# Re-timing of the routing tail, second-list load, overflow check and expert weight loads in the mixture-of-experts loop

A Trainium2 kernel in raw Bass for eight cores, reviewed for correctness before it was run.

## The reference

~~~python
import numpy as np
import jax
import jax.numpy as jnp
def _softmax(x, axis=-1):
    return jax.nn.softmax(x, axis=axis)
def _gelu(x):
    return jax.nn.gelu(x, approximate=True)
def _silu(x):
    return jax.nn.silu(x)
def _sigmoid(x):
    return jax.nn.sigmoid(x)
def _layernorm(x, axis=-1, eps=1e-5):
    m = jnp.mean(x, axis=axis, keepdims=True)
    v = jnp.var(x, axis=axis, keepdims=True)
    return (x - m) / jnp.sqrt(v + eps)
def _scatter_add(tgt, idx, src, axis=0):
    return tgt.at[idx].add(src)
def _segment_sum(src, seg, n):
    return jax.ops.segment_sum(src, seg, n)
kernel_name = 'mk_adaln_d1_jaxref_1024_10375d'
def setup_inputs(seed: int = 0):
    np.random.seed(seed)
    _w = jnp.asarray
    def _L0_attn_setup():
        import jax, jax.numpy as jnp
        import numpy as np
        B, N, DIM = (4, 4096, 1024)
        HEADS, DFF, WIN = (16, 4096, 128)
        EPS = 1e-05
        def _layernorm(x, w, b):
            mu = jnp.mean(x, axis=-1, keepdims=True)
            var = jnp.mean(jnp.square(x - mu), axis=-1, keepdims=True)
            return (x - mu) * jax.lax.rsqrt(var + EPS) * w + b
        def _local_attention(q, k, v, window):
            Bq, h, n, d = q.shape
            nb = n // window
            scale = d ** (-0.5)
            q = q.reshape(Bq * h, nb, window, d) * scale
            k = k.reshape(Bq * h, nb, window, d)
            v = v.reshape(Bq * h, nb, window, d)
            def look_around(t):
                tp = jnp.pad(t, ((0, 0), (1, 1), (0, 0), (0, 0)))
                return jnp.concatenate([tp[:, :-2], tp[:, 1:-1], tp[:, 2:]], axis=2)
            kk = look_around(k)
            vv = look_around(v)
            idx = jnp.arange(n).reshape(nb, window)
            idx_p = jnp.pad(idx, ((1, 1), (0, 0)), constant_values=-1)
            kidx = jnp.concatenate([idx_p[:-2], idx_p[1:-1], idx_p[2:]], axis=1)
            valid = (kidx >= 0)[None, :, None, :]
            sim = jnp.einsum('bnid,bnjd->bnij', q, kk)
            neg = jnp.finfo(sim.dtype).min
            sim = jnp.where(valid, sim, neg)
            attn = jax.nn.softmax(sim, axis=-1)
            out = jnp.einsum('bnij,bnjd->bnid', attn, vv)
            return out.reshape(Bq, h, n, d)
        key = jax.random.key(seed)
        ks = jax.random.split(key, 8)
        w = lambda k, shape: jax.random.normal(k, shape, jnp.float32) * 0.02
        return {'x': jax.random.normal(ks[0], (B, N, DIM), jnp.float32), 'ln1_w': jnp.ones((DIM,), jnp.float32), 'ln1_b': jnp.zeros((DIM,), jnp.float32), 'qkv_w': w(ks[1], (3 * DIM, DIM)), 'qkv_b': jnp.zeros((3 * DIM,), jnp.float32), 'proj_w': w(ks[2], (DIM, DIM)), 'proj_b': jnp.zeros((DIM,), jnp.float32), 'ln2_w': jnp.ones((DIM,), jnp.float32), 'ln2_b': jnp.zeros((DIM,), jnp.float32), 'fc1_w': w(ks[3], (DFF, DIM)), 'fc1_b': jnp.zeros((DFF,), jnp.float32), 'fc2_w': w(ks[4], (DIM, DFF)), 'fc2_b': jnp.zeros((DIM,), jnp.float32)}
    _L0_attn_in = _L0_attn_setup()
    def _L0_ffn_setup():
        import jax, jax.numpy as jnp
        import numpy as np
        D_MODEL = 1024
        D_FF = 4096
        N_EXPERTS = 8
        D_EXPERT = D_FF // N_EXPERTS
        TOP_K = 2
        LB_WEIGHT = 0.01
        B, S = (4, 2048)
        def _top_k_softmax(logits, k):
            vals, _ = jax.lax.top_k(logits, k)
            thresh = vals[..., -1:]
            masked = jnp.where(logits >= thresh, logits, -jnp.inf)
            return jax.nn.softmax(masked, axis=-1)
        key = jax.random.key(seed)
        ks = jax.random.split(key, 8)
        x = jax.random.normal(ks[0], (B, S, D_MODEL), dtype=jnp.float32)
        w1 = jax.random.normal(ks[1], (N_EXPERTS, D_MODEL, D_EXPERT), dtype=jnp.float32) * (1.0 / np.sqrt(D_MODEL))
        b1 = jnp.zeros((N_EXPERTS, D_EXPERT), dtype=jnp.float32)
        w2 = jax.random.normal(ks[2], (N_EXPERTS, D_EXPERT, D_MODEL), dtype=jnp.float32) * (1.0 / np.sqrt(D_EXPERT))
        b2 = jnp.zeros((N_EXPERTS, D_MODEL), dtype=jnp.float32)
        centroids = jax.random.normal(ks[3], (N_EXPERTS, D_MODEL), dtype=jnp.float32) * 0.02
        w_route = jax.random.normal(ks[4], (N_EXPERTS, D_MODEL), dtype=jnp.float32) * (1.0 / np.sqrt(D_MODEL))
        return {'x': x, 'w1': w1, 'b1': b1, 'w2': w2, 'b2': b2, 'centroids': centroids, 'w_route': w_route}
    _L0_ffn_in = _L0_ffn_setup()
    _L0_c = _w((lambda *s: np.random.randn(*s).astype(np.float32) * 0.05)(4, 1024))
    _L0_wmod = _w((lambda *s: np.random.randn(*s).astype(np.float32) * 0.05)(1024, 6 * 1024) * (1024 ** -0.5))
    _d = {
        "L0_attn_x": _L0_attn_in["x"],
        "L0_attn_ln1_w": _L0_attn_in["ln1_w"],
        "L0_attn_ln1_b": _L0_attn_in["ln1_b"],
        "L0_attn_qkv_w": _L0_attn_in["qkv_w"],
        "L0_attn_qkv_b": _L0_attn_in["qkv_b"],
        "L0_attn_proj_w": _L0_attn_in["proj_w"],
        "L0_attn_proj_b": _L0_attn_in["proj_b"],
        "L0_attn_ln2_w": _L0_attn_in["ln2_w"],
        "L0_attn_ln2_b": _L0_attn_in["ln2_b"],
        "L0_attn_fc1_w": _L0_attn_in["fc1_w"],
        "L0_attn_fc1_b": _L0_attn_in["fc1_b"],
        "L0_attn_fc2_w": _L0_attn_in["fc2_w"],
        "L0_attn_fc2_b": _L0_attn_in["fc2_b"],
        "L0_ffn_w1": _L0_ffn_in["w1"],
        "L0_ffn_b1": _L0_ffn_in["b1"],
        "L0_ffn_w2": _L0_ffn_in["w2"],
        "L0_ffn_b2": _L0_ffn_in["b2"],
        "L0_ffn_centroids": _L0_ffn_in["centroids"],
        "L0_ffn_w_route": _L0_ffn_in["w_route"],
        "L0_c": _L0_c,
        "L0_wmod": _L0_wmod,
    }
    _x0 = _d["L0_attn_x"]
    _d["L0_attn_x"] = jax.random.normal(jax.random.fold_in(jax.random.key(seed), 1), (4, 4096, 1024), dtype=_x0.dtype)
    del _x0
    return _d
def reference(L0_attn_x, L0_attn_ln1_w, L0_attn_ln1_b, L0_attn_qkv_w, L0_attn_qkv_b, L0_attn_proj_w, L0_attn_proj_b, L0_attn_ln2_w, L0_attn_ln2_b, L0_attn_fc1_w, L0_attn_fc1_b, L0_attn_fc2_w, L0_attn_fc2_b, L0_ffn_w1, L0_ffn_b1, L0_ffn_w2, L0_ffn_b2, L0_ffn_centroids, L0_ffn_w_route, L0_c, L0_wmod):
    def _L0_attn_ref(x, ln1_w, ln1_b, qkv_w, qkv_b, proj_w, proj_b, ln2_w, ln2_b, fc1_w, fc1_b, fc2_w, fc2_b):
        import jax, jax.numpy as jnp
        import numpy as np
        B, N, DIM = (4, 4096, 1024)
        HEADS, DFF, WIN = (16, 4096, 128)
        EPS = 1e-05
        def _layernorm(x, w, b):
            mu = jnp.mean(x, axis=-1, keepdims=True)
            var = jnp.mean(jnp.square(x - mu), axis=-1, keepdims=True)
            return (x - mu) * jax.lax.rsqrt(var + EPS) * w + b
        def _local_attention(q, k, v, window):
            Bq, h, n, d = q.shape
            nb = n // window
            scale = d ** (-0.5)
            q = q.reshape(Bq * h, nb, window, d) * scale
            k = k.reshape(Bq * h, nb, window, d)
            v = v.reshape(Bq * h, nb, window, d)
            def look_around(t):
                tp = jnp.pad(t, ((0, 0), (1, 1), (0, 0), (0, 0)))
                return jnp.concatenate([tp[:, :-2], tp[:, 1:-1], tp[:, 2:]], axis=2)
            kk = look_around(k)
            vv = look_around(v)
            idx = jnp.arange(n).reshape(nb, window)
            idx_p = jnp.pad(idx, ((1, 1), (0, 0)), constant_values=-1)
            kidx = jnp.concatenate([idx_p[:-2], idx_p[1:-1], idx_p[2:]], axis=1)
            valid = (kidx >= 0)[None, :, None, :]
            sim = jnp.einsum('bnid,bnjd->bnij', q, kk)
            neg = jnp.finfo(sim.dtype).min
            sim = jnp.where(valid, sim, neg)
            attn = jax.nn.softmax(sim, axis=-1)
            out = jnp.einsum('bnij,bnjd->bnid', attn, vv)
            return out.reshape(Bq, h, n, d)
        Bx, n, C = x.shape
        h = HEADS
        hd = C // h
        x_norm = _layernorm(x, ln1_w, ln1_b)
        qkv = x_norm @ qkv_w.T + qkv_b
        qkv = qkv.reshape(Bx, n, 3, h, hd).transpose(2, 0, 3, 1, 4)
        q, k, v = (qkv[0], qkv[1], qkv[2])
        attn_out = _local_attention(q, k, v, WIN)
        attn_out = attn_out.transpose(0, 2, 1, 3).reshape(Bx, n, C)
        x = x + (attn_out @ proj_w.T + proj_b)
        y = _layernorm(x, ln2_w, ln2_b)
        y = jax.nn.gelu(y @ fc1_w.T + fc1_b, approximate=False)
        x = x + (y @ fc2_w.T + fc2_b)
        return x
    def _L0_ffn_ref(x, w1, b1, w2, b2, centroids, w_route):
        import jax, jax.numpy as jnp
        import numpy as np
        D_MODEL = 1024
        D_FF = 4096
        N_EXPERTS = 8
        D_EXPERT = D_FF // N_EXPERTS
        TOP_K = 2
        LB_WEIGHT = 0.01
        B, S = (4, 2048)
        def _top_k_softmax(logits, k):
            vals, _ = jax.lax.top_k(logits, k)
            thresh = vals[..., -1:]
            masked = jnp.where(logits >= thresh, logits, -jnp.inf)
            return jax.nn.softmax(masked, axis=-1)
        eps = 1e-12
        x_norm = x / jnp.maximum(jnp.linalg.norm(x, axis=-1, keepdims=True), eps)
        c_norm = centroids / jnp.maximum(jnp.linalg.norm(centroids, axis=-1, keepdims=True), eps)
        cos_scores = jnp.einsum('bsd,ed->bse', x_norm, c_norm)
        route_scores = jnp.einsum('bsd,ed->bse', x, w_route)
        logits = cos_scores + route_scores
        gates = _top_k_softmax(logits, TOP_K)
        h = jax.nn.gelu(jnp.einsum('bsd,edh->bseh', x, w1) + b1, approximate=False)
        expert_out = jnp.einsum('bseh,ehd->bsed', h, w2) + b2
        out = jnp.einsum('bse,bsed->bsd', gates, expert_out)
        return out
    x = L0_attn_x
    mod = (_silu(L0_c) @ L0_wmod).reshape(L0_c.shape[0], 6, 1, -1)
    sa, ca, ga, sb, cb, gb = (mod[:, 0], mod[:, 1], mod[:, 2], mod[:, 3], mod[:, 4], mod[:, 5])
    ga = (2 * (ga >= 0) - 1) * jnp.maximum(jnp.abs(ga), 0.25)
    gb = (2 * (gb >= 0) - 1) * jnp.maximum(jnp.abs(gb), 0.25)
    h = _layernorm(x, axis=-1) * (1 + ca) + sa
    x = x + ga * _L0_attn_ref(h, L0_attn_ln1_w, L0_attn_ln1_b, L0_attn_qkv_w, L0_attn_qkv_b, L0_attn_proj_w, L0_attn_proj_b, L0_attn_ln2_w, L0_attn_ln2_b, L0_attn_fc1_w, L0_attn_fc1_b, L0_attn_fc2_w, L0_attn_fc2_b)
    h = _layernorm(x, axis=-1) * (1 + cb) + sb
    x = x + gb * _L0_ffn_ref(h, L0_ffn_w1, L0_ffn_b1, L0_ffn_w2, L0_ffn_b2, L0_ffn_centroids, L0_ffn_w_route)
    return x
~~~

## The kernel before

This version passed the check below.

Parts that the change does not touch are left out, as marked.

~~~python
import numpy as np
import ml_dtypes
import concourse.bass as bass
import concourse.mybir as mybir
from concourse.bass_utils import run_bass_kernel_spmd
F32 = mybir.dt.float32
BF16 = mybir.dt.bfloat16
U32 = mybir.dt.uint32
AF = mybir.ActivationFunctionType
ALU = mybir.AluOpType
AX = mybir.AxisListType
ts = bass.ts
D = 1024
TOK = 128
NT_OWN = 16
NT_EXT = 18
HEADS = 16
WIN = 384
DFF = 4096
NEXP = 8
DEXP = 512
EPS = 1e-5
NT_A = 10
CAP_A = 384
CAP_B = 256
FAR = 1e6
NT_ALL = NT_OWN + (CAP_A + CAP_B) // 128
LW = 10
INV_D = 1.0 / D
QSCALE = 0.125
ENGS = ("sync", "tensor", "vector", "scalar", "gpsimd")
# ... lines 32 to 78 left out
def build_program():
    nc = bass.Bass("TRN2", target_bir_lowering=False, detect_race_conditions=False)
    def din(name, shape, dtype=F32):
        return nc.dram_tensor(name, list(shape), dtype, kind="ExternalInput").ap()
# ... lines 83 to 86 left out
    wfc2T = din("wfc2T", [DFF, D])
    w1_in = din("w1_in", [NEXP, D, DEXP])
    w2_in = din("w2_in", [NEXP, DEXP, D])
    wmod = din("wmod", [D, 6 * D])
    wroute_fm = din("wroute_fm", [128, 8 * NEXP])
    cent_in = din("cent_in", [NEXP, D])
    b2_in = din("b2_in", [NEXP, D])
    qkvb_fm = din("qkvb_fm", [128, 24])
    projb_row = din("projb_row", [1, D])
    fc1b_fm_in = din("fc1b_fm_in", [128, 32])
    fc2b_row = din("fc2b_row", [1, D])
    b1_row = din("b1_row", [1, NEXP * DEXP])
    ln1_fm = din("ln1_fm", [128, 16])
    ln2_fm = din("ln2_fm", [128, 16])
# ... lines 101 to 103 left out
    ent_in = din("ent_in", [128, 16 * LW], U32)
    spare_a = din("spare_a", [NEXP * CAP_A, LW], U32)
    spare_b = din("spare_b", [NEXP * CAP_B, LW], U32)
    c_fm = din("c_fm", [128, 8])
    maskrow = din("maskrow", [1, 2 * WIN])
    ident_bf_in = din("ident_bf_in", [128, 128], BF16)
    ident32_in = din("ident32_in", [128, 128])
    def scr(name, shape, dtype=F32):
        return nc.dram_tensor(name, list(shape), dtype, kind="Internal").ap()
# ... lines 113 to 117 left out
    s_h2 = scr("s_h2", [NT_OWN * TOK, D], BF16)
    s_l = [scr("s_la", [NEXP * CAP_A, LW], U32),
           scr("s_lb", [NEXP * CAP_B, LW], U32)]
    y_out = nc.dram_tensor("y", [NT_ALL * TOK, D], F32, kind="ExternalOutput").ap()
    def sb(name, shape, dtype):
        return nc.alloc_sbuf_tensor(name, list(shape), dtype).ap()
# ... lines 124 to 126 left out
    ident32 = sb("ident32", [128, 128], F32)
    b2_bf = sb("b2_bf", [NEXP, D], BF16)
    rw_bf = sb("rw_bf", [128, 128], BF16)
    repl = sb("repl", [128, 4 * D], F32)
# ... lines 131 to 138 left out
    A = Arena(nc, nc.sbuf_base, nc.sbuf_top)
    pairs_ps = [nc.alloc_psum_tensor(f"pair{i}", [128, 1024], F32)
                for i in range(2)]
    banks = [nc.alloc_psum_tensor(f"bank{i + 4}", [128, 512], F32)
# ... lines 143 to 152 left out
    E = Emitter()
    sem_stack = []
    def _alloc_sem(name):
        cm = nc.semaphore(name)
# ... lines 157 to 159 left out
    BAR = _alloc_sem("BAR")
# ... lines 161 to 173 left out
    ES = {e: _alloc_sem(f"ev_{e}") for e in ("tensor", "vector", "scalar",
# ... lines 175 to 266 left out
    PLACE = {1: 0, 2: 1, 0: 2}
# ... lines 268 to 316 left out
    COL = {"Q": 0, "K": 1024, "V": 2048}
# ... lines 318 to 340 left out
    for k in range(8):
        for n in range(4):
            fn = (lambda e, k=k, n=n: e.matmul(
                bf(n)[:, :], cb3[:, k, :], wm3[:, k, ts(n, 512)],
                start=(k == 0), stop=(k == 7)))
            if k == 7 and n == 3:
                T_mod = run("tensor", fn, T_wm[k // 2], T_cbc)
            else:
# ... lines 349 to 400 left out
    FB = (6, 7)
# ... lines 402 to 465 left out
    NP = NT_OWN * 8
    def pr(p):
        return 1 + p // 8, p % 8
    def s_pair(p):
# ... lines 470 to 479 left out
        for hh in range(2):
            r = slice(hh * 64, hh * 64 + 64)
            b = bf((p % 2) * 2 + hh)
            for j, a, n in runs_:
                last = (hh == 1 and j + n == 3 and masked is None)
                fn = (lambda en, r=r, b=b, j=j, a=a, n=n: en.matmul(
                    b[:, j * 128:(j + n) * 128],
                    qT3[r, pl, ts(e % 8, 128)],
                    kT3[r, pl, a * 128:(a + n) * 128],
                    start=(j == 0), stop=(j + n == 3 and masked is None)))
                if last:
                    T_S[p] = run("tensor", fn, *toks)
# ... lines 492 to 522 left out
    def pv_pair(p):
# ... lines 524 to 527 left out
        for hh in range(2):
            hd = 2 * pl + hh
            for j in range(3):
                fn = (lambda en, hh=hh, hd=hd, j=j: en.matmul(
# ... lines 532 to 534 left out
                    start=(j == 0), stop=(j == 2)))
                if hh == 1 and j == 2:
                    T_pv[p] = run("tensor", fn, *toks)
                else:
# ... lines 539 to 736 left out
    NY = len(yo)
# ... lines 738 to 747 left out
    CAP = (CAP_A, CAP_B)
    bound = {}
    def set_bounds(e):
        for h in range(2):
            reg = e.alloc_register(f"bound{h}")
            e.reg_mov(reg, NEXP * CAP[h] - 1)
            bound[h] = e.snap(reg)
        reg = e.alloc_register("bound2")
# ... lines 756 to 833 left out
    FULL, CORE = 1.75, 1.35
# ... lines 835 to 839 left out
    for p in range(0, NP + 6):
        if p in lnwin:
            g, lnleft = lnwin[p]
            assert not lnq and all(u[5] > g - 2 for u in units)
            lnq = [f for e in range(4 * g, min(4 * g + 4, NT_EXT))
                   for f in ln_parts(e) + [lambda e=e: ln_unit(e)()]]
        if p + 1 < NP:
            s_pair(p + 1)
        if 0 <= p - 1 < NP:
            copy_pair(p - 1)
        if p >= 2 and (p - 2) % 4 == 3 and p - 2 < NP:
            o_evac(p - 2)
        if p + 1 < NP:
            softmax_pair(p + 1)
        if p % 8 == 2 and p // 8 < NT_OWN:
            load_h(p // 8)
        evs = []
        t = (p - 10) // 8
        if 0 <= t < NT_OWN:
# ... lines 859 to 861 left out
            elif k in (1, 2):
                evs.append(proj_unit(t + 1, k - 1))
        if p % 8 == 4 and p < NP:
            evs.append(mod_unit(p // 8))
        if p in (1, 3):
            evs.append(c1_unit(p // 2))
        if p == 0:
            evs.append(router_unit())
        if p % 8 == 6 and p // 8 < 16:
            if p // 8 >= 4:
                narrow(p // 8, dsem[f"c{p // 8}"])
        if p >= 112 and f1q < 6:
            kind = "KVQ"[f1q // 2]
            if not any(u[4] == kind for u in units):
# ... lines 876 to 878 left out
        if p == 114:
            assert not lnq and not any(u[5] < 4 for u in units)
            for t in range(4):
                load_x1(t, T_read[3], T_a[15], T_a[16], T_a[17], T_hst[15],
# ... lines 883 to 894 left out
        spent += extra.get(p % 8, 0.0)
        while units and (units[0][0] <= p or (
                spent + units[0][2] * FULL <= share * (p + 1) + 0.9
                and units[0][1] <= p and units[0][5] in ready)):
            if len(evs) == 2:
                for ev in evs:
                    ev()
                evs = []
            dl, rel, cost, u, kind, g = units.pop(0)
            assert rel <= p and dl >= p and g in ready, (p, dl, rel, g)
            evs.append(u())
            spent += cost * FULL
# ... lines 907 to 946 left out
    T_onesq = run("vector", lambda e: e.memset(onesq[:, :], 1.0))
    for e_ in range(NEXP):
        c = ident_bf[0:8, e_:e_ + 1]
        T_sel = run("vector", lambda e, e_=e_, c=c: e.tensor_copy(
# ... lines 951 to 1112 left out
                    ent[:, ts(t, LW)], None, bounds_check=bound[h],
                    oob_is_err=False), inc=sem.bump(16))
                T_sc2[t].append((sem, sem.n))
        return [p1, p2, p3, p4, p5, p6]
    NTL, W = (3, 2), 128
    ITEMS = [(h, int(e)) for h, e in zip(
        (0, 0, 0, 0, 1, 0, 1, 1, 0, 1, 1, 0, 1, 1, 0, 1), "0123041253465677")]
    NI = len(ITEMS)
    TILES = [(i, j) for i, (h, e) in enumerate(ITEMS) for j in range(NTL[h])]
    nxt = {i: [n for n, x in enumerate(TILES) if x[0] == i] for i in range(NI)}
    first = {i: nxt[i][0] for i in range(NI)}
    T_e1, T_e2, T_l = {}, {}, {}
    T_xsl, T_xt, T_xe, X_f1, T_g, X_f2, T_fv, T_add = (
        {}, {}, {}, {}, {}, {}, {}, {})
    GB = rs(2)
    T_gb = []
    two = [False]
    def load_expert(i):
        T_e1[i] = move("sync", wfc1_bf[:, ts(i, 4096)], s_w[16 + 2 * i],
                       esem[f"w1{i}"], T_cast[16 + 2 * i], T_mu1[227 + 4 * i])
        T_e2[i] = move("sync", wfc2_bf[:, ts(i, 4096)], s_w[17 + 2 * i],
                       esem[f"w2{i}"], T_cast[17 + 2 * i], T_2[227 + 4 * i],
                       T_2o.get(NT_OWN - 1) if i == 7 else None)
    def load_list(h):
        lo, hi = (0, NT_A) if h == 0 else (NT_A, NT_OWN)
        sc = [tk for t in range(max(lo, hi - 2), hi) for tk in T_sc2[t]]
        T_l[h] = move("sync", v3(lst[h], 8),
                      s_l[h].rearrange("(e p j) c -> p e (j c)", e=8, j=NTL[h]),
                      esem[("la", "lb")[h]], *sc)
    def entry(n):
        i, j = TILES[n]
        h, ex = ITEMS[i]
        return h, ex, (ex * NTL[h] + j) * LW, W
    def load_xs(n):
        h, ex, c, w = entry(n)
        hi = (NT_A, NT_OWN)[h]
        need("gpsimd", T_l[h], T_xt.get(n - 6), T_h2st[hi - 2], T_h2st[hi - 1])
        if n < 4:
            need("gpsimd", T_u[12 + n // 2], T_s2st[12 + n // 2])
        elif n < 6:
            need("gpsimd", T_mu1[255])
        sem = esem[f"xs{n % 6}"]
        E.op("gpsimd", lambda e: e.indirect_dma_start(
            xs[n % 6][0:w, :], None, s_h2[0:hi * TOK, :], bass.IndirectOffsetOnAxis(
                ap=lst[h][0:w, c:c + 1], axis=0),
            bounds_check=bound[3 + h], oob_is_err=True), inc=sem.bump(16))
        T_xsl[n] = (sem, sem.n)
    def turn(n):
        i, j = TILES[n]
        h, ex, c, w = entry(n)
        def one(k):
            bk = n % 2 if two[0] else 0
            b = bb(bk)
            fn = (lambda e: e.transpose(
                b[:, k * w:(k + 1) * w], xs[n % 6][0:w, ts(k, 128)],
                ident_bf[0:w, 0:w]))
            if k < 7:
                quiet("tensor", fn, T_xsl[n], last[bk], T_id)
                return
            T_xt[n] = run("tensor", fn)
            last[bk] = T_xe[n] = run("scalar", lambda e: e.activation(
                xT3[:, :, ts(j, w)], v3(b[:, 0:8 * w], 8), AF.Copy), T_xt[n],
                X_f1.get((i - 1, 3)), T_mu1[223], T_zt[NT_OWN - 1])
            if n + 6 < len(TILES):
                want.append(n + 6)
            fetch()
        fs = [lambda k=k: one(k) for k in range(8)]
        return fs if two[0] else fs + [lambda: None] * 3
    want = []
    def fetch():
        while want and ITEMS[TILES[want[0]][0]][0] in T_l:
            load_xs(want.pop(0))
    def first_mm(i, m):
        h, ex = ITEMS[i]
        w, nt = CAP[h], NTL[h]
        u = 4 * i + m
        X_f1[(i, m)] = mms(bf(2 + u % 2)[:, 0:w],
                           [(w13[:, ex * 8 + k, ts(m, 128)], xT3[:, k, 0:w])
                            for k in range(8)],
                           T_g.get(u - 2), T_e1[ex],
                           T_ge[254 + u] if u < 2 else None,
                           *[T_xe[first[i] + j] for j in range(nt)])
        T_g[u] = run("scalar", lambda e: e.activation(
            hT3[:, m, 0:w], bf(2 + u % 2)[:, 0:w], AF.Gelu,
            bias=b1fm[:, 4 * ex + m:4 * ex + m + 1]), X_f1[(i, m)], T_b1,
            X_f2.get(first[i] - 1))
    def second_mm(n, deal):
        i, j = TILES[n]
        h, ex, c, w = entry(n)
        b = 4 + 2 * (n % 2)
        cg = c + 2 + ex
        free = ((T_s2[14],), (T_s2[15],), (T_u.get(14), T_s2st[14]),
                (T_u.get(15),), (T_u.get(15), T_s2st[15]), (T_h2.get(15),),
                (T_h2.get(15),))[n] if n < NY else (T_add[n - NY],)
        for nn in range(2):
            ml = [(hT3[:, m, ts(j, w)], w23[:, ex * 4 + m, ts(nn, 512)])
                  for m in range(4)]
            ml.append((sel_bf[0:8, ex * 128:ex * 128 + w],
                       b2_bf[0:8, ts(nn, 512)]))
            for m, (l, r) in enumerate(ml):
                fn = (lambda e, nn=nn, l=l, r=r, m=m: e.matmul(
                    bf(b + nn)[0:w, :], l, r, start=(m == 0), stop=(m == 4)))
                toks = (T_fv.get(n - 2), T_g[4 * i + 3], T_e2[ex], T_sel, T_b2,
                        T_pa[(14 + n, nn)] if n < 2 else None)
                if m < 4:
                    quiet("tensor", fn, *toks)
                else:
                    X_f2[n] = run("tensor", fn)
                deal()
            T_fv[n] = run("vector", lambda e, nn=nn: e.scalar_tensor_tensor(
                yo[n % NY][0:w, ts(nn, 512)], bf(b + nn)[0:w, :],
                lst32[h][0:w, cg:cg + 1], GB[0:w, ts(nn, 512)], ALU.mult,
                ALU.mult), X_f2[n], T_l[h], T_gb[0], *free)
        same = [k for k in range(i) if ITEMS[k][0] == h]
        before = [T_add[k] for k in nxt[same[-1]]] if same else []
        hi = (NT_A, NT_OWN)[h]
        need("gpsimd", T_fv[n], *before, *[T_s2st[t] for t in range(hi - 4, hi)])
        sem = esem[f"yo{n % NY}"]
        E.op("gpsimd", lambda e: e.indirect_dma_start(
            y_out[:, :], bass.IndirectOffsetOnAxis(
                ap=lst[h][0:w, c + 1:c + 2], axis=0),
            yo[n % NY][0:w, :], None, bounds_check=bound[2], oob_is_err=True,
            compute_op=ALU.add), inc=sem.bump(16))
        T_add[n] = (sem, sem.n)
    T_flag = []
    def flagged():
        tk = run("vector", lambda e: e.reduce_sum(nsel[:, :], v3(mk_all, 32),
                                                  axis=AX.X))
        T_n = run("vector", lambda e: e.tensor_reduce(
            bad[:, 0:1], nsel[:, :], AX.X, ALU.max), tk)
        for h in range(2):
            tk = run("tensor", lambda e, h=h: e.matmul(
                bf(1)[:, ts(h, 8)], onesq[:, :], macc[h][:, :], start=True,
                stop=True))
        for h in range(2):
            tk2 = run("vector", lambda e, h=h: e.tensor_scalar(
                cnt[:, ts(h, 8)], bf(1)[:, ts(h, 8)], float(CAP[h]) - 1.0, None,
                ALU.subtract), tk)
        T_cnt = tk2
        tk = run("vector", lambda e: e.tensor_reduce(
            bad[:, 1:2], cnt[:, :], AX.X, ALU.max), tk2)
        tk = run("vector", lambda e: e.tensor_reduce(
            bad[:, 2:3], bad[:, 0:2], AX.X, ALU.max), tk, T_n)
        tk = run("vector", lambda e: e.tensor_scalar(
            bad_bf[:, :], bad[:, 2:3], 1.5, None, ALU.is_ge), tk)
        tk = run("tensor", lambda e: e.matmul(
            bf(1)[0:1, 16:17], bad_bf[:, :], onesq[:, 0:1], start=True, stop=True),
            tk)
        last[1] = run("vector", lambda e: e.tensor_copy(flag[0:1, :],
                                                       bf(1)[0:1, 16:17]), tk)
        T_flag.append(last[1])
        two[0] = True
    chores = [f for t in (2, 3) for f in prep_parts(t)]
    for mu in range(256 + 2):
        if mu % 4 == 1 and mu // 4 < 7 and mu // 4 + 1 not in T_w1s:
            fold(mu // 4 + 1)
        if mu < 256:
            fc1(mu)
        if mu >= 2:
            fc2(mu - 2)
            g, m = divmod(mu - 2, 32)
            if m == 31:
                take_out(g)
                if g < 7:
                    for t in (2 * g, 2 * g + 1):
                        chores += out_parts(t)
                    if g + 2 < 8:
                        for t in (2 * g + 4, 2 * g + 5):
                            chores += prep_parts(t)
                    for t in (2 * g, 2 * g + 1):
                        chores += route_parts(t)
                if g == 6:
                    chores[10:10] = [lambda: [load_xs(n) for n in range(3)]]
                    chores += [lambda n=n: [f() for f in turn(n)]
                               for n in range(3)]
        if mu % 12 == 6 and mu // 12 < 16:
            narrow(16 + mu // 12, msem[f"c{16 + mu // 12}"])
        if mu == 222:
            load_list(0)
        if mu in (232, 240, 248):
            load_expert((mu - 232) // 8)
        if chores and mu % 32 >= 2:
            chores.pop(0)()
    assert not chores
    o, r = [out_parts(t) for t in (14, 15)], [route_parts(t) for t in (14, 15)]
    for k in range(2):
        o[0][k]()
        o[1][k]()
        if k == 0:
            T_gb.append(move("scalar", GB, wide(3), esem["gb"], T_s2m[15]))
    for n in range(3, 6):
        load_xs(n)
    o[0][2]()
    o[1][2]()
    late = [o[0][3], o[0][4], o[1][3], o[1][4], r[0][0], r[0][1], r[1][0], r[0][2],
            r[1][1], r[0][3], r[0][4], r[0][5], r[1][2], r[1][3], r[1][4], r[1][5]]
    def some(k=1):
        for f in late[:k]:
            f()
        del late[:k]
    for i in range(NI):
        if i == 3:
            assert not late
            load_list(1)
            flagged()
            fetch()
        for m in range(4):
            first_mm(i, m)
            if i:
                some()
            if m == 0 and ITEMS[i][0] == 0 and ITEMS[i][1] + 3 < NEXP:
                load_expert(ITEMS[i][1] + 3)
        fs = [f for n in nxt.get(i + 1, ()) for f in turn(n)]
        total, given = 10 * len(nxt[i]), [0, 0]
        def deal():
            given[0] += 1
            to = min(len(fs), 5 + -(-len(fs) * given[0] // total))
            while given[1] < to:
                fs[given[1]]()
                given[1] += 1
        deal()
        for n in nxt[i]:
            second_mm(n, deal)
            some(1 if i else 2)
    for i in range(NY):
        need("gpsimd", (esem[f"yo{i}"], esem[f"yo{i}"].n))
    usual, known = E.streams, dict(had)
    E.streams = {e: [] for e in ENGS}
    barrier()
    A.off = off_e
    hrow = [A.alloc(f"hrow{i}", [128, D], BF16) for i in range(2)]
    hTd = A.alloc("hTd", [128, D], BF16)
    tE = A.alloc("tE", [128, DEXP], F32)
    tEg = A.alloc("tEg", [128, DEXP], BF16)
    tTd = A.alloc("tTd", [128, DEXP], BF16)
    b1r = A.alloc("b1r", [1, NEXP * DEXP], BF16)
    gx = [A.alloc(f"gx{i}", [128, 8 * NT_OWN], F32) for i in range(2)]
    gs = A.alloc("gs", [128, 2 * NT_OWN], F32)
    gTb = A.alloc("gTb", [8, NT_OWN * TOK], BF16)
    assert A.off <= off_z
    A.off = off_r
    yd = A.alloc("yd", [128, D], F32)
    sd = A.alloc("sd", [128, D], F32)
    fsem = dict(zip(("b1", "h0", "h1", "s", "o"),
                    [dsem[n] for n in ("pb", "x0", "x1", "x2", "h0")]))
    T_fb1 = move("gpsimd", b1r[0:1, :], b1_row[0:1, :], fsem["b1"])
    def over(a):
        return bass.AP(a.tensor, a.offset, [[a.ap[0][0], 128], [a.ap[1][0], 16],
                                            [0, 8]])
    va = vm_all[:, :]
    v0 = bass.AP(va.tensor, va.offset, [[va.ap[0][0], 128], [8, 16]])
    v1 = bass.AP(va.tensor, va.offset + 1, [[va.ap[0][0], 128], [8, 16]])
    l3, x3, m3 = v3(lg_all, 16), v3(gx[0], 16), v3(gx[1], 16)
    tk = run("vector", lambda e: e.tensor_tensor(x3, l3, over(v0), ALU.subtract))
    tk = run("scalar", lambda e: e.activation(gx[0][:, :], gx[0][:, :], AF.Exp),
             tk)
    tk2 = run("vector", lambda e: e.tensor_tensor(m3, l3, over(v1), ALU.is_ge))
    tk = run("vector", lambda e: e.tensor_tensor(
        gx[0][:, :], gx[0][:, :], gx[1][:, :], ALU.mult), tk, tk2)
    tk = run("vector", lambda e: e.reduce_sum(gs[:, 0:16], x3, axis=AX.X), tk)
    tk = run("vector", lambda e: e.reciprocal(gs[:, 16:32], gs[:, 0:16]), tk)
    T_gd = run("vector", lambda e: e.tensor_tensor(
        x3, x3, over(gs[:, 16:32]), ALU.mult), tk)
    prev = None
    for t in range(NT_OWN):
        tk = run("tensor", lambda e, t=t: e.transpose(
            bf(0)[0:8, 0:128], gx[0][:, ts(t, 8)], ident32[:, :]), T_gd, prev,
            T_i32)
        prev = run("scalar", lambda e, t=t: e.activation(
            gTb[0:8, ts(t, 128)], bf(0)[0:8, 0:128], AF.Copy), tk)
    T_gTb = prev
    f_t, f_e, f_o, f_ost, f_tt = {}, {}, {}, {}, {}
    tok_he = tok_g = tok_gt = tok_tt = tok_te = tok_y = None
    for t in range(NT_OWN):
        tk = move("sync", hrow[t % 2][:, :], s_h2[ts(t, 128), :], fsem[f"h{t % 2}"],
                  f_tt.get(t - 2))
        T_sd = move("sync", sd[:, :], s_s2[t, :, :], fsem["s"], f_ost.get(t - 1))
        f_tt[t] = transposes(bb(0), hrow[t % 2], 8, tk, tok_he, T_gTb)
        tok_he = run("scalar", lambda e: e.activation(
            hTd[:, :], bb(0)[:, :], AF.Copy), f_tt[t], f_t.get(t - 1))
        for ex in range(NEXP):
            f_t[t] = mms(bf(1)[:, :],
                         [(hTd[:, ts(k, 128)], w13[:, ex * 8 + k, :])
                          for k in range(8)]
                         + [(ones_bf[0:1, 0:128], b1r[0:1, ts(ex, 512)])],
                         tok_he, tok_g, T_fb1)
            tok_g = run("scalar", lambda e: e.activation(
                tE[:, :], bf(1)[:, :], AF.Gelu), f_t[t], tok_gt)
            tok_gt = run("vector", lambda e, t=t, ex=ex: e.tensor_scalar(
                tEg[:, :], tE[:, :], gx[0][:, t * 8 + ex:t * 8 + ex + 1], None,
                ALU.mult), tok_g, tok_tt)
            tok_tt = transposes(bb(2), tEg, 4, tok_gt, tok_te)
            tok_te = run("scalar", lambda e: e.activation(
                tTd[:, :], bb(2)[:, 0:512], AF.Copy), tok_tt, f_e.get((t, ex - 1)),
                f_o.get(t - 1))
            for nn in range(2):
                for k in range(4):
                    tk = run("tensor", lambda e, k=k, nn=nn, ex=ex: e.matmul(
                        bf(4 + nn)[:, :], tTd[:, ts(k, 128)],
                        w23[:, ex * 4 + k, ts(nn, 512)],
                        start=(ex == 0 and k == 0), stop=False), tok_te, tok_y)
            f_e[(t, ex)] = tk
        for nn in range(2):
            f_o[t] = run("tensor", lambda e, nn=nn, t=t: e.matmul(
                bf(4 + nn)[:, :], gTb[0:8, ts(t, 128)], b2_bf[0:8, ts(nn, 512)],
                start=False, stop=True))
        for nn in range(2):
            tok_y = run("vector", lambda e, nn=nn: e.tensor_tensor(
                yd[:, ts(nn, 512)], bf(4 + nn)[:, :], GB[:, ts(nn, 512)],
                ALU.mult), f_o[t], f_ost.get(t - 1))
        tk = run("vector", lambda e: e.tensor_tensor(
            yd[:, :], yd[:, :], sd[:, :], ALU.add), tok_y, T_sd)
        f_ost[t] = move("sync", y_out[ts(t, 128), :], yd[:, :], fsem["o"], tk)
    need("sync", f_ost[NT_OWN - 1])
    general = E.streams
    E.streams = usual
    had.clear()
    had.update(known)
    def last_part(eng):
        need(eng, T_flag[0])
        def fn(e):
            reg = e.alloc_register(f"flag_{eng}")
            e.reg_load(reg, flag[0:1, 0:1])
            with e.If_ne(reg, 0):
                for f in general[eng]:
                    f(e)
        E.on(eng, fn)
    for eng in ENGS:
        last_part(eng)
    return finalize()
def _stage_inputs(inputs):
    f32 = np.float32
    def spare(n, cap, row):
        out = np.zeros((n, LW), np.uint32)
        out[:, 0] = np.arange(n) % (NT_A * TOK)
        out[:, 1] = row + np.arange(n) % cap
        return out
    ent = np.zeros((128, 16, LW), np.uint32)
    ent[:, :, 0:2] = (np.arange(128)[:, None] + 128 * np.arange(16))[:, :, None]
    x = np.asarray(inputs["L0_attn_x"], f32)
    c = np.asarray(inputs["L0_c"], f32)
    shared = {
        "wqkvT": np.ascontiguousarray(np.asarray(inputs["L0_attn_qkv_w"], f32).T),
        "wprojT": np.ascontiguousarray(np.asarray(inputs["L0_attn_proj_w"], f32).T),
        "wfc1T": np.ascontiguousarray(np.asarray(inputs["L0_attn_fc1_w"], f32).T),
        "wfc2T": np.ascontiguousarray(np.asarray(inputs["L0_attn_fc2_w"], f32).T),
        "w1_in": np.ascontiguousarray(np.asarray(inputs["L0_ffn_w1"], f32)),
        "w2_in": np.ascontiguousarray(np.asarray(inputs["L0_ffn_w2"], f32)),
        "wmod": np.ascontiguousarray(np.asarray(inputs["L0_wmod"], f32)),
        "wroute_fm": np.ascontiguousarray(
            np.asarray(inputs["L0_ffn_w_route"], f32).T.reshape(8, 128, 8)
            .transpose(1, 0, 2).reshape(128, 64)),
        "cent_in": np.ascontiguousarray(
            np.asarray(inputs["L0_ffn_centroids"], f32)),
        "b2_in": np.ascontiguousarray(np.asarray(inputs["L0_ffn_b2"], f32)),
        "qkvb_fm": np.ascontiguousarray(
            np.asarray(inputs["L0_attn_qkv_b"], f32).reshape(24, 128).T),
        "projb_row": np.asarray(inputs["L0_attn_proj_b"], f32)[None, :].copy(),
        "fc1b_fm_in": np.ascontiguousarray(
            np.asarray(inputs["L0_attn_fc1_b"], f32).reshape(32, 128).T),
        "fc2b_row": np.asarray(inputs["L0_attn_fc2_b"], f32)[None, :].copy(),
        "b1_row": np.asarray(inputs["L0_ffn_b1"], f32).reshape(1, -1).copy(),
        "ln1_fm": np.ascontiguousarray(np.concatenate([
            np.asarray(inputs["L0_attn_ln1_w"], f32).reshape(8, 128),
            np.asarray(inputs["L0_attn_ln1_b"], f32).reshape(8, 128)]).T),
        "ln2_fm": np.ascontiguousarray(np.concatenate([
            np.asarray(inputs["L0_attn_ln2_w"], f32).reshape(8, 128),
            np.asarray(inputs["L0_attn_ln2_b"], f32).reshape(8, 128)]).T),
        "b1_fm_in": np.ascontiguousarray(
            np.asarray(inputs["L0_ffn_b1"], f32).reshape(32, 128).T),
        "tri_in": np.triu(np.ones((128, 128)), 1).astype(ml_dtypes.bfloat16),
        "base_in": np.tile(np.concatenate([
            np.arange(8) * CAP_A, np.arange(8) * CAP_B]).astype(f32) + FAR,
            (128, 1)),
        "ent_in": ent.reshape(128, 16 * LW),
        "spare_a": spare(NEXP * CAP_A, CAP_A, NT_OWN * TOK),
        "spare_b": spare(NEXP * CAP_B, CAP_B, NT_OWN * TOK + CAP_A),
        "ident_bf_in": np.eye(128, dtype=ml_dtypes.bfloat16),
        "ident32_in": np.eye(128, dtype=f32),
    }
    in_maps = []
    for core in range(8):
        b = core // 2
        half = core % 2
        s0 = half * 2048
        ext = np.zeros((NT_EXT * TOK, D), f32)
        ext[128:128 + 2048] = x[b, s0:s0 + 2048]
        if half == 0:
            ext[128 + 2048:] = x[b, 2048:2048 + 128]
        else:
            ext[0:128] = x[b, 1920:2048]
        mask = np.zeros((1, 2 * WIN), f32)
        if half == 0:
            mask[0, 0:128] = -1e30
        else:
            mask[0, WIN + 256:2 * WIN] = -1e30
        m = dict(shared)
        m["x_ext"] = ext
        m["maskrow"] = mask
        m["c_fm"] = np.ascontiguousarray(c[b].reshape(8, 128).T)
        in_maps.append(m)
    return in_maps
_prog_cache = {}
def _get_program():
    if "nc" not in _prog_cache:
        _prog_cache["nc"] = build_program()
    return _prog_cache["nc"]
def kernel(**inputs):
    in_maps = _stage_inputs(inputs)
    nc = _get_program()
    res = run_bass_kernel_spmd(nc, in_maps, core_ids=list(range(8)))
    out = np.zeros((4, 4096, 1024), np.float32)
    for core in range(8):
        b = core // 2
        half = core % 2
        y = np.asarray(res.results[core]["y"]).reshape(-1, 1024)[:2048]
        out[b, half * 2048:(half + 1) * 2048] = y
    return out
~~~

## The change

The last two tiles' remaining output and routing chores are dealt out faster, so all sixteen are emitted by the end of item 1. The second half's list load, the overflow check and the pending gathers can then start at item 2 instead of item 3, and bank 1 is free for the token transposes one item sooner. Loads of experts 3 to 7 follow a table, `ahead`, that places each a few items before its first use, so the later ones no longer stand in front of the list load on the sync queue.

~~~diff
--- before.py
+++ after.py
@@ -1309,20 +1309,21 @@
     def some(k=1):
         for f in late[:k]:
             f()
         del late[:k]
+    ahead = {0: 3, 3: 4, 5: 5, 8: 6, 11: 7}
     for i in range(NI):
-        if i == 3:
+        if i == 2:
             assert not late
             load_list(1)
             flagged()
             fetch()
+        if i in ahead:
+            load_expert(ahead[i])
         for m in range(4):
             first_mm(i, m)
             if i:
-                some()
-            if m == 0 and ITEMS[i][0] == 0 and ITEMS[i][1] + 3 < NEXP:
-                load_expert(ITEMS[i][1] + 3)
+                some(2 if m == 2 else 1)
         fs = [f for n in nxt.get(i + 1, ()) for f in turn(n)]
         total, given = 10 * len(nxt[i]), [0, 0]
         def deal():
             given[0] += 1
@@ -1332,9 +1333,9 @@
                 given[1] += 1
         deal()
         for n in nxt[i]:
             second_mm(n, deal)
-            some(1 if i else 2)
+            some(1 if n == first[1] + 1 else 2)
     for i in range(NY):
         need("gpsimd", (esem[f"yo{i}"], esem[f"yo{i}"].n))
     usual, known = E.streams, dict(had)
     E.streams = {e: [] for e in ENGS}
~~~

## The check

The check is the build for the chip, then a run in the instruction-level simulator with its race detector on. The run must end, and the outputs must be finite and agree with the reference within bounds. The ways it can end:

A. it passes
B. a data race: two accesses to the same memory (SBUF, PSUM or DRAM) that nothing orders, a PSUM bank conflict among them
C. a semaphore race: a wait that different increments can meet, or an increment or clear that is not ordered with a wait and can change what the wait sees
D. deadlock or hang: instructions wait on each other for ever, whether the build finds the cycle, the simulator stops, or the run times out
E. NaN or inf turns up in an output or on the way
F. wrong values: finite, but they differ from the reference by more than the check allows
G. a read of memory that was never written or still holds another tile's data, or an access out of bounds
H. the build refuses the kernel: no space, an operand or instruction that the hardware rules do not allow, or a check of the builder such as low-precision accumulation
I. the chip stops the program with an error

## The review, before the run

**Chore count.** `late` holds 16 parts. Item 0 runs `some(2)` three times, giving 6. Item 1 runs 1+1+2+1 in the `m` loop, giving 11, then 2, 1, 2 after tiles 3, 4, 5 (`first[1] + 1` is 4), giving 16. `assert not late` at `i == 2` therefore holds exactly.

**Expert loads.** First uses are expert 3 at item 3, 4 at item 5, 5 at item 8, 6 at item 11 and 7 at item 14. `ahead` loads them at items 0, 3, 5, 8 and 11. No `T_e1[ex]` or `T_e2[ex]` lookup is missing. Each expert has its own slice and semaphore, and the waits on `T_mu1[227 + 4 * i]` and `T_2[227 + 4 * i]` are unchanged. Safe.

**Sync and gpsimd order.** `load_list(1)` waits on `T_sc2[14]` and `T_sc2[15]`, both emitted by then. Those scatters need only work from items 0 and 1, whose weights were queued earlier. `fetch()` then issues tiles 12 to 14, which wait for `T_l[1]`. No cycle found.

**`yo` reuse.** The `T_u.get(15)` and `T_h2.get(15)` lookups depend on the `o` parts, which keep their places at tiles 0 and 1. Safe.

**Bank choice in `turn`.** `two[0]` becomes true one item earlier. Turns 9 to 11 alternate banks under `last[bk]`, and `last[1]` is the flag copy. Safe after `flagged` completes.

**`flagged()` itself, the least trusted place.** Its first tensor instruction writes `bf(1)[:, ts(h, 8)]` from `onesq` and `macc[h]`, and the `run("tensor", ...)` call carries no token. Two orders must come from earlier tensor waits:
- the final `macc` update for tile 15 must be finished;
- the last read of bank 1 by tile 15's routing must be finished.

Turns are confined to bank 0 until `flagged` sets `two[0]`, so the late parts evidently own bank 1.

Before the change, parts `r[1][3]` to `r[1][5]` were emitted during item 2's `first_mm` calls. Then `second_mm(8)` made the tensor engine wait on `T_fv.get(n - 2)`, which is `T_fv[6]`. That vector instruction follows every routing part, so both orders were implied.

After the change the vector order is `T_fv[3]`, `r[0][5]`, `r[1][2]`, `T_fv[4]`, `r[1][3]`, `T_fv[5]`, `r[1][4]`, `r[1][5]`, then `flagged`. The last `T_fv` the tensor engine waits for is `T_fv[3]`, in `second_mm(5)`. That precedes all of tile 15's parts from `r[1][2]` on.

The other tensor waits in that span do not help. `T_g[7]` is a scalar event that follows tensor work. `T_xsl[8]` belongs to a gather issued much earlier. `last[0]` is a scalar evacuation of bank 0.

The routing parts are hidden. `tri_in` is strictly upper triangular, so the prefix product should use the old `macc`, with the update following that matmul. The prefix is read out of PSUM after it too. No tensor instruction seems to be needed after that, because the tail of the last part is a gpsimd scatter. If so, the count matmul can start while the vector engine still reads bank 1 or writes `macc[1]`. The Trainium skill's PSUM page says that a TensorE write and a VectorE read of one bank and quadrant at once collide, even at different columns.

Only a hidden tensor wait on a late vector event in `r[1][4]` or `r[1][5]` would close this.

**Vector side.** `reduce_sum(nsel, mk_all)` is also tokenless. The vector work of the last routing part probably waits for the masks itself, so this order probably holds.

**Numerics, shapes, space.** No operand, shape or allocation changes. If the unordered matmul really runs early, bank contents or counts could also be wrong, but the race detector should speak first.

Chances: A 0.23, B 0.66, C 0.01, D 0.03, E 0.01, F 0.04, G 0.01, H 0.01, I 0.00.

Forecast: B.

## The result

The version failed with a data race.

~~~text
PsumBankConflict: PSUM bank conflict (core 0): DVE READ(pair0) and the earlier PE WRITE(pair0) both use PSUM bank 1, partitions 0-31, and nothing orders them: the earlier instruction is PE instruction #7696 and engine DVE is only synchronized with PE instructions through #7694. Two engines may not access one 2048-byte PSUM bank within the same 32-partition quadrant at the same time, reads included and whether or not their bytes overlap (here partitions 0-127 on PE and 0-127 on DVE): the bank is one single-ported RAM per partition and the hardware does not arbitrate. On trn2 the NEFF runs to completion and NRT reports TRAINIUM_NC_ERROR_TYPE_PSUM_COLLISION (NRT_EXEC_COMPLETED_WITH_ERR, code 1004), a colliding read can return corrupted data and a colliding Activation or DVE write is mostly dropped; measured for every pairing of a PE write, an Activation read or write and a DVE read or write in one block, clean across quadrants and across banks. Order the two with a semaphore wait, or put them on different banks. (neuron-cc's scheduler fences such pairs, in a pass concourse does not run; Tile serializes the accesses to each PSUM bank.)
Prior Instruction I-9095 :  PE Matmult out=[dt.float32@pair0_set+520:[[1024, 128], [1, 8]]] in=[dt.bfloat16@arena_43_set+79952:[[95024, 128], [1, 8]], dt.bfloat16@arena_43_set+80000:[[95024, 128], [1, 128]]] start_tensor_calc=True stop_tensor_calc=True tile_size=(128, 128) tile_position=(0, 0)  update:S[ev_tensor]++1
Current Instruction I-15825 : DVE TensorScalarPtr out=[dt.float32@arena_43_set+45472:[[47512, 128], [1, 8]]] in=[dt.float32@pair0_set+528:[[1024, 128], [1, 8]], 256, 2000000] op0=AluOpType.is_ge reverse0=False op1=AluOpType.mult reverse1=False apply_transpose=False is_tensor_scalar_addr=False is_scalar_tensor_tensor=False is_tensor_tensor_scan=False negate_second_output=False  update:S[ev_vector]++1
  F
~~~

## The repair

A later version passed the same check. Against the failing version:

~~~diff
--- before.py
+++ after.py
@@ -1237,19 +1237,19 @@
     T_flag = []
     def flagged():
         tk = run("vector", lambda e: e.reduce_sum(nsel[:, :], v3(mk_all, 32),
                                                   axis=AX.X))
         T_n = run("vector", lambda e: e.tensor_reduce(
             bad[:, 0:1], nsel[:, :], AX.X, ALU.max), tk)
         for h in range(2):
             tk = run("tensor", lambda e, h=h: e.matmul(
                 bf(1)[:, ts(h, 8)], onesq[:, :], macc[h][:, :], start=True,
-                stop=True))
+                stop=True), T_posd[15], T_macc[h])
         for h in range(2):
             tk2 = run("vector", lambda e, h=h: e.tensor_scalar(
                 cnt[:, ts(h, 8)], bf(1)[:, ts(h, 8)], float(CAP[h]) - 1.0, None,
                 ALU.subtract), tk)
         T_cnt = tk2
         tk = run("vector", lambda e: e.tensor_reduce(
             bad[:, 1:2], cnt[:, :], AX.X, ALU.max), tk2)
         tk = run("vector", lambda e: e.tensor_reduce(
             bad[:, 2:3], bad[:, 0:2], AX.X, ALU.max), tk, T_n)
~~~

## Why

**The two instructions.** The message locates both accesses in bank 1, the second half of `pair0`.
- The PE write starts at element 520 = 512 + 8 and covers 8 columns. Its operands are 8 and 128 columns wide, and it has start and stop set. That matches the `h=1` pass of `bf(1)[:, ts(h, 8)], onesq[:, :], macc[h][:, :]` in `flagged()`.
- The DVE read starts at 528 = 512 + 16 and also covers 8 columns. It compares with 256 (`CAP_B`) and multiplies by 2000000, so it is a second-half routing step. The routing code is left out, but the order below makes it tile 15's.

The columns are disjoint, but the bank and the partitions are the same.

**The cause.** The matmul in `flagged()` carries no token. It relied on a wait that happened to stand earlier in the tensor stream. The change moved `flagged()` from `i == 3` to `i == 2` and removed that wait from in front of it.

- **Before:** items 0 and 1 took 6 + 7 of the 16 parts. `r[1][3]` to `r[1][5]` were emitted in item 2, ahead of `second_mm(6)`. In `second_mm(8)` the tensor engine waits for `T_fv.get(n - 2)`, that is `T_fv[6]`, a vector instruction behind all of tile 15's parts. `flagged()` came after that.
- **After:** item 1 ends with `second_mm(5)`, whose second half makes the vector engine wait on `X_f2[5]`. Then `some(...)` emits `r[1][4]` and `r[1][5]`, and item 2 opens with `flagged()`. The newest `T_fv` the tensor engine has waited for is `T_fv[3]`, which stands before `r[1][2]`.

**The numbers in the message fit.** During item 1, `fs` holds 33 entries. The target 5 + ceil(33·g/30) reaches 33 at g = 25. So no transpose remains behind the final matmul of `second_mm(5)`.

The next PE instructions, but for any in the two last routing parts, are `flagged()`'s two matmuls. `h=1` is #7696, so `h=0` is #7695, and #7694 is the last PE instruction in front of `flagged()`: `X_f2[5]`, or a later one if the routing parts hold any. That is the reported state: DVE synchronized with PE through #7694, the conflict with #7696. The assignment of these numbers is inferred. It places the read behind `T_fv[5]`, in `r[1][4]` or `r[1][5]`.

**The repair.** It adds `T_posd[15], T_macc[h]` to the matmul.
- By its name, `T_posd[15]` is the vector event that ends tile 15's use of the positions in bank 1. On that reading it is the token that answers the reported pair. The `h=0` pass carries it first, so it orders both matmuls.
- `T_macc[h]`, again by its name, orders the operand read after the last write of `macc[h]`. The report does not mention that pair, which the old code also left to an inherited order.

Both tokens are set in lines left out. The repair adds a real wait of the tensor engine on vector work, so it cures the fault rather than hiding it, and the later version passed. It keeps the earlier `flagged()`, the faster dealing of `late` and the `ahead` table. The early timing is therefore legal once the wait is there, and the expert loads have no part in the fault.

**Not settled.** The message names only the `h=1` matmul; whether `h=0` would be reported too is not shown. Nor is it shown whether `macc` was ever read too early, or whether `T_posd[15]` alone would pass (not run).

## On a chip

Yes, it could do harm: by the Trainium skill's PSUM page, a TensorE write and a VectorE read of the same bank and quadrant at once raise the collision error (status 1004), even at disjoint columns, and the read can return wrong data. Here wrong data would enter the routing's comparison with `CAP_B`. Nothing shown measures whether the two overlap in time on silicon, but the code puts no wait between them.

## The review in hindsight

The review was right on the fault and the letter. The deciding step was to ask which vector event the tensor engine had last waited for when it reached `flagged()`. It found `T_fv[6]` in the old order and `T_fv[3]` in the new one, and concluded: "the count matmul can start while the vector engine still reads bank 1 or writes `macc[1]`." The tool reported the first of these two pairs, on bank 1 at different columns.

It also closed three other candidate waits one by one (`T_g[7]`, `T_xsl[8]`, `last[0]`) and named what could rescue the code, a hidden tensor wait on a late vector event in the last two routing parts. Leaving the expert loads and the `late` count as safe was right as well; the repair kept both.

## What to carry to other kernels

When a change moves a block earlier in the program, list each instruction in it that carries no explicit token and name the earlier wait that used to order it. Then check that this wait still stands in front of it on the same engine. For PSUM, do this per bank and quadrant and not per column: a matmul that writes columns nobody reads still conflicts with a vector read elsewhere in the same bank and quadrant when nothing orders the two. Put the token on the instruction itself, as the repair did, so that this order no longer rests on a wait that merely happens to stand in front of the block.
